# Full attention: rebalanced maximum/shift schedule, per-head-pair query loads, and reciprocals paced by score position

A Trainium2 kernel in raw Bass, reviewed for correctness before it was run.

## The reference

~~~python
import numpy as np
import jax
import jax.numpy as jnp
def _softmax(x, axis=-1):
    return jax.nn.softmax(x, axis=axis)
def _gelu(x):
    return jax.nn.gelu(x, approximate=True)
def _silu(x):
    return jax.nn.silu(x)
def _sigmoid(x):
    return jax.nn.sigmoid(x)
def _layernorm(x, axis=-1, eps=1e-5):
    m = jnp.mean(x, axis=axis, keepdims=True)
    v = jnp.var(x, axis=axis, keepdims=True)
    return (x - m) / jnp.sqrt(v + eps)
def _scatter_add(tgt, idx, src, axis=0):
    return tgt.at[idx].add(src)
def _segment_sum(src, seg, n):
    return jax.ops.segment_sum(src, seg, n)
kernel_name = 'mk_vit_tower_d1_tok_img256_03ee64'
def setup_inputs(seed: int = 0):
    np.random.seed(seed)
    _w = jnp.asarray
    def _rec_inputs():
        import jax
        import jax.numpy as jnp
        _rk = jax.random.key(seed)
        x = (-0.000209053 + 0.999977 * jax.random.normal(jax.random.fold_in(_rk, 1), (4, 256, 56, 56), jnp.float32))
        return x
    x = _rec_inputs()
    def _L0_tok_setup():
        import jax, jax.numpy as jnp
        import numpy as np
        B, EMB, HT, WD = (32, 256, 56, 56)
        NH, WS, SHIFTED = (8, 4, True)
        def _rel_indices(ws):
            coords = np.array([[i, j] for i in range(ws) for j in range(ws)])
            rel = coords[None, :, :] - coords[:, None, :] + ws - 1
            return jnp.asarray(rel)
        def _shift_masks(ws):
            m = np.zeros((ws * ws, ws * ws), np.float32)
            s = ws * (ws // 2)
            m[-s:, :-s] = -np.inf
            m[:-s, -s:] = -np.inf
            col = m.reshape(ws, ws, ws, ws).transpose(1, 0, 3, 2).reshape(ws * ws, ws * ws)
            return (jnp.asarray(m), jnp.asarray(col))
        key = jax.random.key(seed)
        ks = jax.random.split(key, 6)
        x = jax.random.normal(ks[0], (B, EMB, HT, WD), jnp.float32)
        s = 1.0 / np.sqrt(EMB)
        w1 = jax.random.uniform(ks[1], (3 * EMB, EMB), jnp.float32, -s, s)
        b1 = jax.random.uniform(ks[2], (3 * EMB,), jnp.float32, -s, s)
        w2 = jax.random.uniform(ks[3], (EMB, EMB), jnp.float32, -s, s)
        b2 = jax.random.uniform(ks[4], (EMB,), jnp.float32, -s, s)
        pos_emb = jax.random.normal(ks[5], (2 * WS - 1, 2 * WS - 1), jnp.float32)
        return {'x': x, 'w1': w1, 'b1': b1, 'w2': w2, 'b2': b2, 'pos_emb': pos_emb}
    _L0_tok_all = _L0_tok_setup()
    _L0_tok_in = {k: v for k, v in _L0_tok_all.items() if k in ('w1', 'b1', 'w2', 'b2', 'pos_emb', )}
    del _L0_tok_all
    def _L0_attn_setup():
        import jax, jax.numpy as jnp
        import numpy as np
        B, N, C, H = (4096, 64, 256, 8)
        key = jax.random.key(seed)
        ks = jax.random.split(key, 6)
        return {'x': jax.random.normal(ks[0], (B, N, C), dtype=jnp.float32), 'qkv_w': jax.random.normal(ks[1], (C, 3 * C), dtype=jnp.float32) * 0.02, 'qkv_b': jax.random.normal(ks[2], (3 * C,), dtype=jnp.float32) * 0.02, 'proj_w': jax.random.normal(ks[3], (C, C), dtype=jnp.float32) * 0.02, 'proj_b': jax.random.normal(ks[4], (C,), dtype=jnp.float32) * 0.02, 'rpb_table': jax.random.normal(ks[5], (2 * N - 1, H), dtype=jnp.float32) * 0.02}
    _L0_attn_all = _L0_attn_setup()
    _L0_attn_in = {k: v for k, v in _L0_attn_all.items() if k in ('qkv_w', 'qkv_b', 'proj_w', 'proj_b', 'rpb_table', )}
    del _L0_attn_all
    def _L0_ffn_setup():
        import jax, jax.numpy as jnp
        import numpy as np
        B, S, D = (8, 4096, 256)
        H = 4 * D
        CAPACITY = 0.5
        key = jax.random.key(seed)
        ks = jax.random.split(key, 6)
        x = jax.random.normal(ks[0], (B, S, D), dtype=jnp.float32)
        attention_mask = jnp.zeros((B, 1, 1, S), dtype=jnp.float32)
        wr = jax.random.normal(ks[1], (D, 1), dtype=jnp.float32) * 0.02
        br = jnp.zeros((1,), dtype=jnp.float32)
        w1 = jax.random.normal(ks[2], (D, H), dtype=jnp.float32) * 0.02
        b1 = jnp.zeros((H,), dtype=jnp.float32)
        w2 = jax.random.normal(ks[3], (H, D), dtype=jnp.float32) * 0.02
        b2 = jnp.zeros((D,), dtype=jnp.float32)
        return {'x': x, 'attention_mask': attention_mask, 'wr': wr, 'br': br, 'w1': w1, 'b1': b1, 'w2': w2, 'b2': b2}
    _L0_ffn_all = _L0_ffn_setup()
    _L0_ffn_in = {k: v for k, v in _L0_ffn_all.items() if k in ('attention_mask', 'wr', 'br', 'w1', 'b1', 'w2', 'b2', )}
    del _L0_ffn_all
    return {
        "x": x,
        "L0_tok_w1": _L0_tok_in["w1"],
        "L0_tok_b1": _L0_tok_in["b1"],
        "L0_tok_w2": _L0_tok_in["w2"],
        "L0_tok_b2": _L0_tok_in["b2"],
        "L0_tok_pos_emb": _L0_tok_in["pos_emb"],
        "L0_attn_qkv_w": _L0_attn_in["qkv_w"],
        "L0_attn_qkv_b": _L0_attn_in["qkv_b"],
        "L0_attn_proj_w": _L0_attn_in["proj_w"],
        "L0_attn_proj_b": _L0_attn_in["proj_b"],
        "L0_attn_rpb_table": _L0_attn_in["rpb_table"],
        "L0_ffn_attention_mask": _L0_ffn_in["attention_mask"],
        "L0_ffn_wr": _L0_ffn_in["wr"],
        "L0_ffn_br": _L0_ffn_in["br"],
        "L0_ffn_w1": _L0_ffn_in["w1"],
        "L0_ffn_b1": _L0_ffn_in["b1"],
        "L0_ffn_w2": _L0_ffn_in["w2"],
        "L0_ffn_b2": _L0_ffn_in["b2"],
    }
def reference(x, L0_tok_w1, L0_tok_b1, L0_tok_w2, L0_tok_b2, L0_tok_pos_emb, L0_attn_qkv_w, L0_attn_qkv_b, L0_attn_proj_w, L0_attn_proj_b, L0_attn_rpb_table, L0_ffn_attention_mask, L0_ffn_wr, L0_ffn_br, L0_ffn_w1, L0_ffn_b1, L0_ffn_w2, L0_ffn_b2):
    import jax
    import jax.numpy as jnp
    def _L0_tok_ref(x, w1, b1, w2, b2, pos_emb):
        import jax, jax.numpy as jnp
        import numpy as np
        B, EMB, HT, WD = (32, 256, 56, 56)
        NH, WS, SHIFTED = (8, 4, True)
        def _rel_indices(ws):
            coords = np.array([[i, j] for i in range(ws) for j in range(ws)])
            rel = coords[None, :, :] - coords[:, None, :] + ws - 1
            return jnp.asarray(rel)
        def _shift_masks(ws):
            m = np.zeros((ws * ws, ws * ws), np.float32)
            s = ws * (ws // 2)
            m[-s:, :-s] = -np.inf
            m[:-s, -s:] = -np.inf
            col = m.reshape(ws, ws, ws, ws).transpose(1, 0, 3, 2).reshape(ws * ws, ws * ws)
            return (jnp.asarray(m), jnp.asarray(col))
        b, c, ht, wd = x.shape
        ws, nh = (WS, NH)
        e = c // nh
        xt = x.reshape(b, c, ht * wd).transpose(0, 2, 1)
        qkv = xt @ w1.T + b1
        qkv = qkv.reshape(b, ht, wd, c, 3)
        if SHIFTED:
            qkv = jnp.roll(qkv, (-ws // 2, -ws // 2), axis=(1, 2))
        Wh, Ww = (ht // ws, wd // ws)
        qkv = qkv.reshape(b, Wh, ws, Ww, ws, e, nh, 3)
        qkv = qkv.transpose(0, 6, 1, 3, 2, 4, 5, 7).reshape(b, nh, Wh, Ww, ws * ws, e, 3)
        Q, K, V = (qkv[..., 0], qkv[..., 1], qkv[..., 2])
        scale = jnp.sqrt(jnp.float32(c / nh))
        wei = jnp.einsum('bhijpe,bhijqe->bhijpq', Q, K) / scale
        rel = _rel_indices(ws)
        wei = wei + pos_emb[rel[..., 0], rel[..., 1]]
        if SHIFTED:
            row_mask, col_mask = _shift_masks(ws)
            wei = wei.at[:, :, -1, :].add(row_mask)
            wei = wei.at[:, :, :, -1].add(col_mask)
        attn = jax.nn.softmax(wei, axis=-1)
        out = jnp.einsum('bhijpq,bhijqe->bhijpe', attn, V)
        out = out.reshape(b, nh, Wh, Ww, ws, ws, e)
        out = out.transpose(0, 2, 4, 3, 5, 1, 6).reshape(b, ht, wd, nh * e)
        out = out.reshape(b, ht * wd, c)
        return out @ w2.T + b2
    def _L0_attn_ref(x, qkv_w, qkv_b, proj_w, proj_b, rpb_table):
        import jax, jax.numpy as jnp
        import numpy as np
        B, N, C, H = (4096, 64, 256, 8)
        Bw, Nw, Cd = x.shape
        nh = rpb_table.shape[1]
        dh = Cd // nh
        scale = dh ** (-0.5)
        qkv = (x @ qkv_w + qkv_b).reshape(Bw, Nw, 3, nh, dh)
        q, k, v = (qkv[:, :, 0], qkv[:, :, 1], qkv[:, :, 2])
        attn = jnp.einsum('bnhd,bmhd->bhnm', q * scale, k)
        coords = jnp.arange(Nw)
        rel_idx = coords[:, None] - coords[None, :] + (Nw - 1)
        bias = jnp.transpose(rpb_table[rel_idx], (2, 0, 1))
        attn = jax.nn.softmax(attn + bias[None], axis=-1)
        out = jnp.einsum('bhnm,bmhd->bnhd', attn, v).reshape(Bw, Nw, Cd)
        return out @ proj_w + proj_b
    def _L0_ffn_ref(x, attention_mask, wr, br, w1, b1, w2, b2):
        import jax, jax.numpy as jnp
        import numpy as np
        B, S, D = (8, 4096, 256)
        H = 4 * D
        CAPACITY = 0.5
        b, s, d = x.shape
        weights = (jnp.einsum('bsd,do->bso', x, wr) + br)[..., 0]
        k = max(1, int(CAPACITY * s))
        kk = k - 1 if k > 1 else 1
        _, idx = jax.lax.top_k(weights, k)
        sel_idx = idx[:, :kk]
        sel = jnp.take_along_axis(x, sel_idx[:, :, None], axis=1)
        h = jax.nn.gelu(jnp.einsum('bkd,dh->bkh', sel, w1) + b1)
        y = jnp.einsum('bkh,hd->bkd', h, w2) + b2
        w_sel = jnp.take_along_axis(weights, sel_idx, axis=1)
        y = y * w_sel[..., None]
        batch_idx = jnp.arange(b)[:, None]
        processed = jnp.zeros_like(x).at[batch_idx, sel_idx].set(y)
        return processed + x
    h = _L0_tok_ref(x, L0_tok_w1, L0_tok_b1, L0_tok_w2, L0_tok_b2, L0_tok_pos_emb)
    h = h + _L0_attn_ref(_layernorm(h, axis=-1), L0_attn_qkv_w, L0_attn_qkv_b, L0_attn_proj_w, L0_attn_proj_b, L0_attn_rpb_table)
    h = h + _L0_ffn_ref(_layernorm(h, axis=-1), L0_ffn_attention_mask, L0_ffn_wr, L0_ffn_br, L0_ffn_w1, L0_ffn_b1, L0_ffn_w2, L0_ffn_b2)
    return h
_drawn_inputs = setup_inputs
def setup_inputs(seed=0):
    import zlib
    import numpy as np
    out = dict(_drawn_inputs(seed))
    spreads = {'L0_ffn_b1': (0.0, 0.8), 'L0_ffn_b2': (0.0, 0.341)}
    factors = {'L0_attn_rpb_table': 200.0}
    for name, (base, spread) in spreads.items():
        noise = np.random.default_rng([zlib.crc32(name.encode()), seed]).standard_normal(out[name].shape)
        drawn = base * np.exp(spread * noise) if base else spread * noise
        out[name] = jnp.asarray(drawn.astype(out[name].dtype))
    for name, factor in factors.items():
        out[name] = (out[name] * factor).astype(out[name].dtype)
    return out
~~~

## The kernel before

This version passed the check below.

Parts that the change does not touch are left out, as marked.

~~~python
from contextlib import ExitStack
import concourse.bass as bass
from concourse import mybir
ALU = mybir.AluOpType
ACT = mybir.ActivationFunctionType
AX = mybir.AxisListType
F32 = mybir.dt.float32
F32R = mybir.dt.float32r
B = 4
C = 256
CT = C // 128
SIDE = 56
N = SIDE * SIDE
NH = 8
DH = C // NH
WS = 4
GROUP = SIDE // 2 * WS
UNIT = 2 * GROUP
UNITS = B * N // UNIT
HALFROW = SIDE // 2
CH = 448
CHUNKS = B * N // CH
PER_IMAGE = N // CH
QT = 112
NQ = CH // QT
G = 2
HG = NH // G
FIRST = 64
KT = 1 + (N - FIRST) // 128
SLOTS = 5
STACK = 3 * DH
HID = 4 * C
HT = HID // 128
KEEP = max(1, N // 2) - 1
REL = 127
NEG = -1.0e30
EPS = 1e-5
def view(dram, offset, dims):
    return bass.AP(dram.tensor, offset, dims)
ONE = 1
# ... lines 41 to 48 left out
def setup_tables(nc, d):
    with ExitStack() as ctx:
        sb = lambda n, s, t=F32: ctx.enter_context(nc.sbuf_tensor(n, s, t))
        sem = lambda n: ctx.enter_context(nc.semaphore(n))
# ... lines 53 to 66 left out
        def _(sp):
# ... lines 68 to 82 left out
            for v in (1, 3):
                for off in (half * GROUP, half):
                    for part in (0, 28):
                        sp.dma_start(table(v, off + part * GROUP, [[GROUP, 28], [1, 28]]), d.negs).then_inc(masked, 16)
                        sp.dma_start(table(v, off + part * GROUP + 28, [[GROUP, 28], [1, 28]]),
                                     d.negs).then_inc(masked, 16)
# ... lines 89 to 125 left out
def window_attention(nc, d):
    with ExitStack() as ctx:
        sb = lambda n, s, t=F32: ctx.enter_context(nc.sbuf_tensor(n, s, t))
        ps = lambda n, s: ctx.enter_context(nc.psum_tensor(n, s, F32))
        sems = []
        def sem(name):
            sems.append(ctx.enter_context(nc.semaphore(name)))
# ... lines 133 to 165 left out
        JOBS = 2 * CT + 2
        SCALE = 1.0 / float(DH) ** 0.5
        @block.sync
        def _(sp):
# ... lines 170 to 176 left out
            for u in range(2):
                sp.dma_start(xT[u][:, :, :], d.x[u]).then_inc(x_in[u], 16)
            def pair(m, last_row):
                sp.wait_ge(logit_ready, ONE + 4 * m)
                for half in range(2):
# ... lines 182 to 222 left out
        def _(pe):
# ... lines 224 to 226 left out
            def project_qk(n, u, jobs):
                pe.wait_ge(x_in[u], ONE + 8 * (n - u) + 16)
                for job in jobs:
                    if job < 2:
                        pe.wait_ge(v_kept, ONE + 2 * n)
                    else:
                        pe.wait_ge(qk_kept, ONE + 2 * CT * n + job - 1)
                    for c in range(CT):
# ... lines 235 to 237 left out
            def project_v(n, u, half):
# ... lines 239 to 243 left out
                mm.then_inc(qkv_ready, 1)
            def scores(n, u, half):
                k = 2 * n + half
                pe.wait_ge(logit_ready, ONE + k)
                pe.wait_ge(qk_kept, ONE + 2 * CT * (n + 1))
                for c in range(CT):
                    for j in range(4):
                        rows = slice(32 * j, 32 * j + 32)
                        q = qk[u][rows, c, half * GROUP:(half + 1) * GROUP]
                        kk = qk[u][rows, CT + c, half * GROUP:(half + 1) * GROUP]
                        mm = nc.tensor.matmul(ps_s[:, j, c * GROUP:(c + 1) * GROUP], q, kk, start=True, stop=True)
                mm.then_inc(s_ready, 1)
# ... lines 256 to 263 left out
            def weigh(n, u, half):
# ... lines 265 to 267 left out
                for c in range(CT):
                    for j in range(4):
                        nc.tensor.matmul(ps_t[32 * j:32 * j + 32, 0, c * GROUP:(c + 1) * GROUP],
                                         v[u][:, half, (4 * c + j) * DH:(4 * c + j + 1) * DH],
                                         probT[half][:, 2 * j + c, :], start=True, stop=True)
                for c in range(CT):
# ... lines 274 to 277 left out
            def unit(n, u, more):
                scores(n, u, 1)
                if more:
                    project_qk(n + 1, 1 - u, range(2 * CT - 1))
# ... lines 282 to 289 left out
                if more:
                    scores(n + 1, 1 - u, 0)
                weigh(n, u, 1)
            project_qk(0, 0, range(2 * CT))
            project_v(0, 0, 0)
            project_v(0, 0, 1)
            scores(0, 0, 0)
            with pe.Fori(0, UNITS // 2 - 1) as m:
                unit(2 * m, 0, True)
# ... lines 299 to 302 left out
        def _(dve):
            dve.wait_ge(consts_in, ONE + 16 * (3 + 2 * CT))
            def logits(n, u, half):
                k = 2 * n + half
                dve.wait_ge(s_ready, ONE + k + 1)
                if u:
                    dve.wait_ge(odd_in, ONE + 16 * CT * (n + 1))
                table = (tab_odd if u else tab)[:, half, :, :].rearrange("p c k -> p (c k)")
                table = table.unsqueeze(1).broadcast_to([GROUP, 4, CT * GROUP])
                nc.vector.scalar_tensor_tensor(
# ... lines 313 to 315 left out
                dve.wait_ge(logit_ready, ONE + k + 1)
                nc.vector.tensor_reduce(top[half][:, :], logit[half][:, :, :], AX.X, ALU.max).then_inc(top_ready, 1)
            def keep_v(n, u):
                for half in range(2):
# ... lines 320 to 393 left out
def project_qkv(nc, d):
    with ExitStack() as ctx:
        sb = lambda n, s, t=F32: ctx.enter_context(nc.sbuf_tensor(n, s, t))
        ps = lambda n, s: ctx.enter_context(nc.psum_tensor(n, s, F32))
        sems = []
        def sem(name):
            sems.append(ctx.enter_context(nc.semaphore(name)))
# ... lines 401 to 437 left out
        QK = 2 * CT
        SCALE = float(DH) ** -0.5
        @block.sync
        def _(sp):
# ... lines 442 to 450 left out
            def stores(m):
                sp.wait_ge(h_kept, ONE + 2 * m + 2)
                sp.dma_start(d.h1[m], h1[:, :, :]).then_inc(h_out, 16)
                for job in range(QK):
                    sp.wait_ge(hi_ready, ONE + QK * m + job + 1)
                    sp.dma_start((d.q, d.k)[job // CT][job % CT, 0][:, bass.ds(m * CH, CH)], hi[job % 2][:, :].bitcast(F32)).then_inc(parts_out[job % 2], 16)
                    sp.wait_ge(lo_ready, ONE + QK * m + job + 1)
                    sp.dma_start((d.q, d.k)[job // CT][job % CT, 1][:, bass.ds(m * CH, CH)], lo[job % 2][:, :].bitcast(F32)).then_inc(parts_out[job % 2], 16)
                sp.wait_ge(v_kept, ONE + 2 * m + 2)
                sp.dma_start(d.v[m].rearrange("(i p) c -> p i c", p=QT), v[:, :, :]).then_inc(v_out, 16)
# ... lines 461 to 595 left out
            keep_v(CHUNKS - 1)
        @block.scalar
        def _(act):
            def keep_xT(m):
                act.wait_ge(v_ready, ONE + 2 * m)
                for c in range(CT):
                    act.wait_ge(xT_ready, ONE + CT * m + c + 1)
                    nc.scalar.activation(xnT[:, c, :], ps_x[:, c, 0:CH], ACT.Copy).then_inc(xT_kept, 1)
            def keep(m):
                for job in range(QK):
                    act.wait_ge(q_ready, ONE + QK * m + job + 1)
                    act.wait_ge(lo_ready, ONE + QK * m + job - job % 2)
                    nc.scalar.activation(full[job % 2][:, :], ps_q[:, job % 2, 0:CH], ACT.Identity,
                                         bias=bias_col[:, job:job + 1],
                                         scale=SCALE if job < CT else 1.0).then_inc(full_ready, 1)
            act.wait_ge(bias_set, ONE + 1)
            keep_xT(0)
            with act.Fori(0, CHUNKS - 1) as m:
                keep(m)
                keep_xT(m + 1)
            keep(CHUNKS - 1)
BLK = 128
AHEAD = 5 * BLK
PHASES = B * G
GROUP_BLOCKS = [range(-(-7 * s // 2), -(-7 * (s + 1) // 2)) for s in range(PER_IMAGE)]
TILE_BLOCK = [7 * s // 2 for s in range(PER_IMAGE)]
MAX_EACH = HG * PER_IMAGE
SPILLS = [10, 16, 10, 16, 10, 16, 10]
TURN_AFTER = 4
SUM_TILES = [(1, 2, 3, 4)] + [(t, t + 1, t + 2) for t in range(5, 23, 3)] + [(23, 24)]
def max_entries():
    entries, ends = [], []
    for s, blocks in enumerate(GROUP_BLOCKS):
        entries += [("max", s, blocks[0], j, c) for j in range(HG) for c in range(PER_IMAGE)]
        for p in range(2):
            entries += [("max", s, r, j, c) for r in blocks[1:] for j in (2 * p, 2 * p + 1) for c in range(PER_IMAGE)]
            entries.append(("turn", s, p))
    for e in [e for e in entries if e[0] == "turn"]:
        at = entries.index(e)
        entries.remove(e)
        entries.insert(min(len(entries), at + TURN_AFTER), e)
    maxes, need = 0, [MAX_EACH * (blocks[-1] + 1) + spill for blocks, spill in zip(GROUP_BLOCKS, SPILLS)]
    need[-1] -= SPILLS[-1]
    for n, e in enumerate(entries):
        maxes += e[0] == "max"
        if maxes == need[len(ends)] and (n + 1 == len(entries) or entries[n + 1][0] == "max"):
            ends.append(n + 1)
    begins = [SPILLS[-1]] + ends[:-1]
    slots = [[(e, 0) for e in range(a, z)] for a, z in zip(begins, ends)]
    slots[-1] += [(e, 1) for e in range(SPILLS[-1])]
    return entries, slots
def full_attention(nc, d):
    with ExitStack() as ctx:
        sb = lambda n, s, t=F32: ctx.enter_context(nc.sbuf_tensor(n, s, t))
        ps = lambda n, s: ctx.enter_context(nc.psum_tensor(n, s, F32))
        sems = []
        def sem(name):
            sems.append(ctx.enter_context(nc.semaphore(name)))
            return sems[-1]
        keys = [sb(f"keys{u}", [STACK + 1, HG, N], F32R) for u in range(2)]
        queries = [sb(f"queries{u}", [STACK + 1, HG, AHEAD], F32R) for u in range(2)]
        values = [sb(f"values{u}", [128, KT, HG * DH]) for u in range(2)]
        corner_hi = sb("corner_hi3", [128, HG, BLK], F32R)
        corner_lo = sb("corner_lo3", [128, HG, BLK], F32R)
# ... lines 660 to 662 left out
        ident_r = sb("ident_r", [128, 128], F32R)
        ones = sb("ones3", [128, 2, DH])
        tops = sb("tops", [BLK, HG, 4, PER_IMAGE])
        shift = sb("shift", [BLK, 2, KT, 2])
# ... lines 667 to 669 left out
        SB = 3
        MB = 3
# ... lines 672 to 680 left out
        k_in = [[sem(f"k_in{u}_{j}") for j in range(HG)] for u in range(2)]
        v_in, q_in = [sem(f"v_in{u}") for u in range(2)], [sem(f"q_in{u}") for u in range(2)]
        corner_in, ahead_in = sem("corner_in3"), sem("ahead_in")
        shift_in = [sem(f"shift_in{p}") for p in range(2)]
        o_kept, den_kept, recip_done, out_ready = sem("o_kept3"), sem("den_kept"), sem("recip_done"), sem("out_ready")
        out_out = [sem(f"out_out{u}") for u in range(2)]
        HALVES = PER_IMAGE * PHASES
        TILES = HG * KT
        SUMS = len(SUM_TILES)
        D_ITEMS = SUMS + 1
        BEHIND = SLOTS - 1
        RECIPS = 8
        NORMALIZE_AT = 21
        ROUND = G * PER_IMAGE
        entries, slots = max_entries()
        ENTRIES = len(entries)
        assert ENTRIES % MB == 0
        ADDS = [len(tiles) - 1 for tiles in SUM_TILES]
        ADDS_HALF = sum(ADDS)
        start_counts(nc, sems, {tile_used: BEHIND})
        block = ctx.enter_context(nc.Block())
        class Half:
            def __init__(self, n, k):
                q, r = divmod(k, ROUND)
                self.h = n * ROUND + k
                self.hm = r
# ... lines 707 to 711 left out
                self.v = r % 2
                self.has_before = not (n is FIRST_ROUND and k == 0)
                self.has_next = not (n is FIRST_ROUND and k == HALVES - 1)
        FIRST_ROUND = 0
        def halves(engine, half):
# ... lines 717 to 722 left out
        def after(x):
# ... lines 724 to 726 left out
            n.p = x.p + int(wraps)
            n.b = x.b + int(wraps and x.g == 1)
            return n
        def last_phase(x):
            return isinstance(x.h, int) and x.h >= HALVES - PER_IMAGE
        def score_bank(hm, i):
            return (i + hm) % SB
        def bank_before(hm, i):
            if i >= SB:
                return i - SB + 1
            before = (hm - 1) % ROUND
            return max(k for k in range(TILES) if score_bank(before, k) == score_bank(hm, i)) + 1 - TILES
        def keys_of(t):
            return (0, FIRST) if t == 0 else (FIRST + 128 * (t - 1), 128)
        def entry_of_turn(s, p):
            return entries.index(("turn", s, p))
        def added(t):
            n = 0
            for tiles, adds in zip(SUM_TILES, ADDS):
                if t in tiles:
                    return n + max(1, tiles.index(t))
                n += adds
        @block.sync
        def _(sp):
            def load_keys(x, j):
                for row, part in ((0, 0), (DH, 1), (2 * DH, 0)):
                    sp.dma_start(keys[x.u][row:row + DH, j, :].bitcast(F32),
                                 d.k[x.g, part, j * DH:(j + 1) * DH, bass.ds(x.b * N, N)]).then_inc(k_in[x.u][j], 16)
            def load_values(x):
                cols = slice(x.g * HG * DH, (x.g + 1) * HG * DH)
                sp.dma_start(values[x.u][0:FIRST, 0, :], d.v_rows[x.b, 0:FIRST, cols]).then_inc(v_in[x.u], 16)
                sp.dma_start(values[x.u][:, 1:KT, :],
                             d.v_rows[x.b, FIRST:N, cols].rearrange("(t p) c -> p t c", p=128)).then_inc(v_in[x.u], 16)
            def load_queries(x):
                at = BLK * TILE_BLOCK[x.s]
                w = min(AHEAD, N - at)
                for row, part in ((0, 0), (DH, 0), (2 * DH, 1)):
                    sp.dma_start(queries[x.v][row:row + DH, :, 0:w].bitcast(F32),
                                 d.q[x.g, part, :, bass.ds(x.b * N + at, w)].rearrange("(j d) n -> d j n", j=HG)
                                 ).then_inc(q_in[x.v], 16)
            def load_ahead(x):
                for row, part in ((0, 0), (DH, 0), (2 * DH, 1)):
                    sp.dma_start(queries[1 - x.v][row:row + DH, :, 4 * BLK:5 * BLK].bitcast(F32),
                                 d.q[x.g, part, :, bass.ds(x.b * N, BLK)].rearrange("(j d) n -> d j n", j=HG)
                                 ).then_inc(ahead_in, 16)
            def load_corner(x):
                sp.dma_start(corner_hi[:, :, :].bitcast(F32), d.corner[x.g, :, 0]).then_inc(corner_in, 16)
                sp.dma_start(corner_lo[:, :, :].bitcast(F32), d.corner[x.g, :, 1]).then_inc(corner_in, 16)
            def shifts(x, p):
                sp.wait_ge(m_used, ONE + ENTRIES * x.p + entry_of_turn(x.s, p) + 1)
                for j in range(2):
                    sp.dma_start(queries[x.v][STACK:STACK + 1, 2 * p + j, 0:4 * BLK].bitcast(F32),
                                 shift_rows[p][j:8:2, :].bitcast(F32)).then_inc(shift_in[p], 16)
            def store(x):
                sp.wait_ge(out_ready, ONE + x.h + 1)
                sp.dma_start(d.a2[G * PER_IMAGE * x.b + G * x.s + x.g], out[x.v][:, :]).then_inc(out_out[x.v], 16)
            def half(x):
                y = after(x)
                if x.has_next:
                    sp.wait_ge(s_ready, ONE + TILES * x.h)
                    load_queries(y)
                    if y.s == PER_IMAGE - 1 and not last_phase(y):
                        load_ahead(after(y))
                    more = not last_phase(x)
                    if more and x.s < HG:
                        load_keys(phase_after(x), x.s)
                    if more and x.s == 1:
                        load_corner(phase_after(x))
                    if more and x.s == HG:
                        load_values(phase_after(x))
                    shifts(y, 0)
                if x.has_before:
                    store(half_before(x))
                if x.has_next:
# ... lines 801 to 823 left out
        def _(pool):
# ... lines 825 to 835 left out
            def normalize(h, v):
                pool.wait_ge(recip_done, ONE + RECIPS * (h + 1))
                nc.gpsimd.tensor_tensor(out[v][:, :], out[v][:, :], den[:, :], ALU.mult).then_inc(out_ready, 1)
            def half(x):
                n = 0
                for k, tiles in enumerate(SUM_TILES):
                    if x.has_before or k > 1:
                        pool.wait_ge(d_used, ONE + x.h * D_ITEMS + (k if k > 1 else k - 1))
                    for before, t in zip(tiles, tiles[1:]):
                        pool.wait_ge(exp_done, ONE + x.h * TILES + HG * (t + 1))
                        left = prob[:, before % SLOTS, :, :]
                        if before != tiles[0]:
# ... lines 848 to 851 left out
                        n += 1
                        if t == NORMALIZE_AT and x.has_before:
                            normalize(x.h - 1, 1 - x.v)
            half(Half(FIRST_ROUND, 0))
# ... lines 856 to 863 left out
        def _(pe):
            pe.wait_ge(idr_set, ONE + 1)
            def score(x, t, j):
                at, k = keys_of(t)
                i = HG * t + j
                if t == 0 and j % 2 == 0:
                    pe.wait_ge(shift_in[j // 2], ONE + 32 * (x.h + 1))
                if x.has_before or i >= SB:
                    pe.wait_ge(exp_done, ONE + x.h * TILES + bank_before(x.hm, i))
                o = ps_s[0:k, score_bank(x.hm, i), :]
                last = t == KT - 1 and x.s == 0
                own = (CH * x.s) % BLK
                mm = nc.tensor.matmul(o[:, 0:CH], keys[x.u][:, j, at:at + k], queries[x.v][:, j, own:own + CH],
                                      start=True, stop=not last, skip_group_check=last)
                if last:
                    for part in (corner_hi, corner_lo):
                        mm = nc.tensor.matmul(o[:, 0:BLK], ident_r[:, :], part[:, j, :],
                                              start=False, stop=part is corner_lo, skip_group_check=True)
                mm.then_inc(s_ready, 1)
            def weigh(x, t):
                pe.wait_ge(exp_done, ONE + x.h * TILES + HG * (t + 1))
                if t == 0:
                    pe.wait_ge(o_kept, ONE + x.h)
                    if x.s == 0:
                        pe.wait_ge(v_in[x.u], ONE + 32 * (x.b + 1))
                for j in range(HG):
                    mm = nc.tensor.matmul(ps_o[j * DH:(j + 1) * DH, 0:CH], values[x.u][:, t, j * DH:(j + 1) * DH],
                                          prob[:, t % SLOTS, j, :], start=(t == 0), stop=(t == KT - 1))
                mm.then_inc(tile_used, 1)
            def total(x, k):
                if k == 0:
                    pe.wait_ge(den_kept, ONE + x.h)
                else:
                    pe.wait_ge(summed, ONE + x.h * ADDS_HALF + sum(ADDS[:k]))
                for j in range(HG):
                    moving = prob[:, 0, j, :] if k == 0 else tile_sum[(k - 1) % 2][:, j, :]
                    mm = nc.tensor.matmul(ps_d[j * DH:(j + 1) * DH, 0:CH], ones[:, int(k > 0), :], moving,
                                          start=(k == 0), stop=(k == SUMS))
                mm.then_inc(d_used, 1)
            def fill(y, e, next_phase):
                kind, group, *what = entries[e]
                p = y.p + next_phase
                if not (isinstance(p, int) and p == 0 and e < MB):
                    pe.wait_ge(m_used, ONE + ENTRIES * p + e - MB + 1)
                if kind == "turn":
                    pair, = what
                    pe.wait_ge(shift_ready, ONE + 2 * PER_IMAGE * p + 2 * group + pair + 1)
                    base = TILE_BLOCK[group]
                    nc.tensor.transpose(ps_m[0:8, e % MB, 0:BLK],
                                        shift[:, pair, base:base + 4, :].rearrange("q b j -> q (b j)"),
                                        ident[:, :]).then_inc(m_ready, 1)
                    return
                r, j, c = what
                u, v = (y.u + next_phase) % 2, (y.v + group + PER_IMAGE * next_phase - y.s) % 2
                very_first = isinstance(p, int) and p == 0 and group == 0
                ahead = r == GROUP_BLOCKS[group][0] and not very_first
                if group == 0 and r == 0 and c == 0:
                    pe.wait_ge(k_in[u][j], ONE + 48 * (y.b + int(next_phase and y.g == 1) + 1))
                    if j == 0 and not very_first:
                        pe.wait_ge(ahead_in, ONE + 48 * p)
                if j == 0 and c == 0 and r == (0 if very_first else GROUP_BLOCKS[group][1]):
                    pe.wait_ge(q_in[v], ONE + 24 * (y.h - y.v) + 48)
                tile = queries[1 - v if ahead else v]
                at = 4 * BLK if ahead else BLK * (r - TILE_BLOCK[group])
                rows = min(BLK, N - BLK * r)
                corner = r == 0 and c == PER_IMAGE - 1
                if corner and j == 0:
                    pe.wait_ge(corner_in, ONE + 32 * (p + 1))
                o = ps_m[0:rows, e % MB, :]
                mm = nc.tensor.matmul(o[:, 0:CH], tile[0:STACK, j, at:at + rows], keys[u][0:STACK, j, c * CH:(c + 1) * CH],
                                      start=True, stop=not corner, skip_group_check=corner)
                if corner:
                    mm = nc.tensor.matmul(o[:, CH - BLK:CH], corner_hi[:, j, :], ident_r[:, :],
                                          start=False, stop=True, skip_group_check=True)
                mm.then_inc(m_ready, 1)
            bursts = {i: [] for i in range(TILES)}
            for t in range(0, KT, 2):
                i = HG * min(t + 2, KT) + 3
                bursts[i % TILES] += [(weigh, k, i >= TILES) for k in range(t, min(t + 2, KT))]
            bursts[HG * 4 + 3].append((total, 0, False))
            for k, tiles in enumerate(SUM_TILES):
                i = HG * tiles[-1] + 15
                while not bursts[i % TILES]:
                    i += 1
                bursts[i % TILES].append((total, k + 1, i >= TILES))
            for i in bursts:
                bursts[i].sort(key=lambda item: not item[2])
            def half(x):
                y = after(x)
                slot = [(e, n) for e, n in slots[y.s] if not (n and last_phase(y))] if x.has_next else []
                done = 0
                for i in range(TILES):
                    score(x, i // HG, i % HG)
                    while done < len(slot) and (done + 1) * TILES <= (i + 1) * len(slot):
                        fill(y, *slot[done])
                        done += 1
                    for what, k, of_before in bursts[i]:
                        if not of_before:
                            what(x, k)
                        elif x.has_before:
                            what(before(x), k)
            def before(x):
# ... lines 966 to 974 left out
            weigh(end, KT - 1)
            for i in range(TILES):
                for what, k, of_before in bursts[i]:
                    if of_before and what is total:
                        total(end, k)
        @block.scalar
        def _(act):
# ... lines 982 to 985 left out
            def half(x):
                for t in range(KT):
                    at, k = keys_of(t)
                    act.wait_ge(tile_used, ONE + x.h * KT + t)
                    if t > SLOTS:
                        act.wait_ge(summed, ONE + x.h * ADDS_HALF + added(t - SLOTS))
                    elif t == SLOTS:
                        act.wait_ge(d_used, ONE + x.h * D_ITEMS + 1)
                    elif x.has_before:
                        act.wait_ge(summed, ONE + (x.h - 1) * ADDS_HALF + added(t + KT - SLOTS))
                    for j in range(HG):
                        i = HG * t + j
                        act.wait_ge(s_ready, ONE + x.h * TILES + i + 1)
                        nc.scalar.activation(prob[0:k, t % SLOTS, j, :], ps_s[0:k, score_bank(x.hm, i), 0:CH],
                                             ACT.Exp).then_inc(exp_done, 1)
                    if t == 3 and x.has_before:
                        keep_den(x.h - 1)
            halves(act, half)
            keep_den(HALVES - 1)
        @block.vector
        def _(dve):
            def take(y, e, next_phase):
                kind, group, *what = entries[e]
                p = y.p + next_phase
                dve.wait_ge(m_ready, ONE + ENTRIES * p + e + 1)
                if kind == "turn":
                    pair, = what
                    dve.wait_ge(shift_in[pair], ONE + 32 * y.h)
                    nc.vector.tensor_copy(shift_rows[pair][:, :], ps_m[0:8, e % MB, 0:BLK]).then_inc(m_used, 1)
                    return
                r, j, c = what
                blocks = GROUP_BLOCKS[group]
                rows = min(BLK, N - BLK * r)
                nc.vector.tensor_reduce(tops[0:rows, j, r - blocks[0], c:c + 1], ps_m[0:rows, e % MB, 0:CH],
                                        AX.X, ALU.max).then_inc(m_used, 1)
                if r == blocks[-1] and j % 2 == 1 and c == PER_IMAGE - 1:
                    pair = slice(j - 1, j + 1)
                    dve.wait_ge(m_used, ONE + ENTRIES * p + e + 1)
                    nc.vector.tensor_reduce(shift[:, j // 2, blocks[0]:blocks[-1] + 1, :].rearrange("q b j -> q j b"),
                                            tops[:, pair, 0:len(blocks), :],
                                            AX.X, ALU.max, negate=True).then_inc(shift_ready, 1)
            def keep_out(h, v):
                dve.wait_ge(tile_used, ONE + BEHIND + KT * (h + 1))
                dve.wait_ge(out_out[v], ONE + 8 * (h - v))
                nc.vector.tensor_copy(out[v][:, :], ps_o[:, 0:CH]).then_inc(o_kept, 1)
            def recip(h, piece):
                w = CH // RECIPS
                if piece == 0:
                    dve.wait_ge(den_kept, ONE + h + 1)
                nc.vector.reciprocal(den[:, piece * w:(piece + 1) * w],
                                     den[:, piece * w:(piece + 1) * w]).then_inc(recip_done, 1)
            FIRST_RECIP, RECIP_STEP, KEEP_AT = 24, 6, 4
            def half(x):
                y = after(x)
                slot = [(e, n) for e, n in slots[y.s] if not (n and last_phase(y))] if x.has_next else []
                for at in range(max(len(slot), FIRST_RECIP + RECIP_STEP * RECIPS)):
                    if at == KEEP_AT * int(x.has_next) and x.has_before:
                        keep_out(x.h - 1, 1 - x.v)
                    if at < len(slot):
                        take(y, *slot[at])
                    piece, off = divmod(at - FIRST_RECIP, RECIP_STEP)
                    if off == 0 and 0 <= piece < RECIPS and x.has_before:
                        recip(x.h - 1, piece)
            nc.vector.memset(tops[:, :, :, :], 0.0).then_inc(tops_set, 1)
            nc.vector.memset(shift[:, :, :, :], 0.0).then_inc(tops_set, 1)
            nc.vector.memset(ones[0:FIRST, 0, :], 1.0).then_inc(ones_set, 1)
            nc.vector.memset(ones[FIRST:128, 0, :], 0.0).then_inc(ones_set, 1)
            for u in range(2):
                nc.vector.memset(values[u][FIRST:128, 0, :], 0.0).then_inc(ones_set, 1)
            nc.vector.memset(prob[FIRST:128, 0, :, :], 0.0).then_inc(ones_set, 1)
            dve.wait_ge(tops_set, ONE + 2)
            for e in range(slots[0][-1][0] + 1):
                take(Half(FIRST_ROUND, 0), e, 0)
            halves(dve, half)
            end = HALVES - 1
            keep_out(end, end % 2)
            for piece in range(RECIPS):
                recip(end, piece)
def gated_ffn(nc, d):
    with ExitStack() as outer:
        osb = lambda n, s, t=F32: outer.enter_context(nc.sbuf_tensor(n, s, t))
        xnT = osb("xnT4", [128, CHUNKS, CT, CH])
        gate = osb("gate", [QT, B, PER_IMAGE * NQ])
        project_out(nc, d, xnT, gate)
        ffn(nc, d, xnT, gate)
def project_out(nc, d, xnT, gate):
    with ExitStack() as ctx:
        sb = lambda n, s, t=F32: ctx.enter_context(nc.sbuf_tensor(n, s, t))
        ps = lambda n, s: ctx.enter_context(nc.psum_tensor(n, s, F32))
        sems = []
        def sem(name):
            sems.append(ctx.enter_context(nc.semaphore(name)))
# ... lines 1078 to 1210 left out
        def _(dve):
# ... lines 1212 to 1246 left out
            with dve.Fori(0, CHUNKS // 2) as m2:
                for i in range(2):
                    m = 2 * m2 + i
                    norm(m, i, flat[:, bass.ds(m * NQ, NQ)])
def ffn(nc, d, xnT, gate):
    with ExitStack() as ctx:
        sb = lambda n, s, t=F32: ctx.enter_context(nc.sbuf_tensor(n, s, t))
        ps = lambda n, s: ctx.enter_context(nc.psum_tensor(n, s, F32))
        sems = []
        def sem(name):
            sems.append(ctx.enter_context(nc.semaphore(name)))
            return sems[-1]
        TILES = N // QT
# ... lines 1260 to 1262 left out
        b_down = sb("b_down", [QT, C])
        row = [sb(f"gate_row{i}", [QT, N]) for i in range(2)]
        own = sb("own", [QT, TILES])
        hits = sb("hits", [QT, 2, N], mybir.dt.bfloat16)
        ties = sb("ties", [QT, 2, QT], mybir.dt.bfloat16)
        count = sb("count", [QT, TILES, 4])
        rank = sb("rank", [QT, TILES])
        kept = sb("kept", [QT, TILES])
        earlier = sb("earlier", [QT, QT])
        base = [sb(f"base5{i}", [QT, NQ, C]) for i in range(3)]
        coefs = [sb(f"coefs{i}", [QT, TILES]) for i in range(2)]
        hT = sb("hT", [128, HT, CH])
        y = sb("y", [QT, NQ, C])
# ... lines 1276 to 1287 left out
        OPS = 4 * TILES - 2
        BUFFER = [j % 2 for j in range(PER_IMAGE - 1)] + [2]
        USES = [BUFFER.count(i) for i in range(3)]
        @block.sync
        def _(sp):
            sp.dma_start(row[0][:, :], view(d.gate, 0, [[0, QT], [1, N]])).then_inc(row_in[0], 16)
            sp.dma_start(w_up[:, :, :], d.w_up.rearrange("(t p) n -> p t n", p=128)).then_inc(consts_in, 16)
            sp.dma_start(w_down[:, :, :], d.w_down.rearrange("(t p) n -> p t n", p=128)).then_inc(consts_in, 16)
            sp.dma_start(b_up[:, :], d.b_up.rearrange("(t p) -> p t", p=128),
                         allow_slow_non_contiguous=True).then_inc(consts_in, 16)
            sp.dma_start(b_down[:, :], view(d.b_down, 0, [[0, QT], [1, C]])).then_inc(consts_in, 16)
            sp.dma_start(row[1][:, :], view(d.gate, N, [[0, QT], [1, N]])).then_inc(row_in[1], 16)
            def load(m, i):
                sp.dma_start(base[i][:, :, :], d.base[m]).then_inc(base_in[i], 16)
# ... lines 1302 to 1312 left out
            for b in range(B):
                if 2 <= b + 1 < B:
                    sp.wait_ge(counted, ONE + OPS * b)
                    sp.dma_start(row[(b + 1) % 2][:, :], view(d.gate, (b + 1) * N, [[0, QT], [1, N]])
                                 ).then_inc(row_in[(b + 1) % 2], 16)
                image(b, b == B - 1)
# ... lines 1319 to 1326 left out
        def _(pe):
            pe.wait_ge(consts_in, ONE + 64)
            def up(m, t):
                if t < 4:
                    pe.wait_ge(h_kept, ONE + HT * m)
                else:
                    pe.wait_ge(h_kept, ONE + HT * m + t - 3)
                for c in range(CT):
# ... lines 1335 to 1359 left out
        def _(dve):
# ... lines 1361 to 1364 left out
            def compare(b, i):
                a, z = i * QT, (i + 1) * QT
                mine = own[:, i:i + 1]
                gates = row[b % 2]
                def tally(lo, hi, op, slot):
                    nc.vector.tensor_scalar(hits[:, i % 2, lo:hi], gates[:, lo:hi], mine, 0.0, op, ALU.add,
                                            accum_out=count[:, i, slot:slot + 1]).then_inc(counted, 1)
                if i > 1:
                    dve.wait_ge(counted, ONE + OPS * b + 4 * (i - 1) - 1)
                elif b > 0:
                    dve.wait_ge(ranked, ONE + b)
                if i > 0:
                    tally(0, a, ALU.is_ge, 0)
                if i < TILES - 1:
                    tally(z, N, ALU.is_gt, 1)
                tally(a, z, ALU.is_gt, 2)
# ... lines 1381 to 1408 left out
            take_own(0)
            for i in range(TILES):
                compare(0, i)
            settle(0)
# ... lines 1413 to 1424 left out
def vit_tower(nc, d):
    def scratch(name, shape, dt=F32):
        return nc.dram_tensor(name, shape, dt, kind="Internal").ap()
# ... lines 1428 to 1445 left out
def kernel(**inputs):
# ... lines 1447 to 1454 left out
    x = rolled(rolled(np.asarray(inputs["x"]), 2), 3)
    w1 = np.asarray(inputs["L0_tok_w1"]).reshape(DH, NH, 3, C)
    arrays = {
        "x": x.reshape(B, CT, 128, SIDE // WS, WS, 2, HALFROW).transpose(0, 3, 2, 1, 5, 4, 6).reshape(
# ... lines 1459 to 1479 left out
    for name, a in arrays.items():
        a = np.ascontiguousarray(a)
        launch[f"in_{name}"] = a
        ap = nc.dram_tensor(f"in_{name}", a.shape, mb.dt.from_np(a.dtype), kind="ExternalInput").ap()
        d.__dict__[name] = ap
    d.out = nc.dram_tensor("out", (CHUNKS, CH, C), F32, kind="ExternalOutput").ap()
# ... lines 1486 to 1489 left out
~~~

## The change

The change evens out the per-half work of the shift pass in `full_attention`. `SPILLS` moves more maxima of the next group into short halves, and `TURN_AFTER` brings each transpose one entry closer. Query loads are split by head pair, so the tensor engine can start the first pair's maxima once that pair's three row blocks have landed. The reciprocal pieces are placed at fixed fractions of the score stream instead of at fixed entry numbers, so they keep pace with slots of any length.

~~~diff
--- before.py
+++ after.py
@@ -619,10 +619,10 @@
 PHASES = B * G
 GROUP_BLOCKS = [range(-(-7 * s // 2), -(-7 * (s + 1) // 2)) for s in range(PER_IMAGE)]
 TILE_BLOCK = [7 * s // 2 for s in range(PER_IMAGE)]
 MAX_EACH = HG * PER_IMAGE
-SPILLS = [10, 16, 10, 16, 10, 16, 10]
-TURN_AFTER = 4
+SPILLS = [10, 22, 10, 22, 10, 22, 16]
+TURN_AFTER = 3
 SUM_TILES = [(1, 2, 3, 4)] + [(t, t + 1, t + 2) for t in range(5, 23, 3)] + [(23, 24)]
 def max_entries():
     entries, ends = [], []
     for s, blocks in enumerate(GROUP_BLOCKS):
@@ -759,12 +759,14 @@
                              d.v_rows[x.b, FIRST:N, cols].rearrange("(t p) c -> p t c", p=128)).then_inc(v_in[x.u], 16)
             def load_queries(x):
                 at = BLK * TILE_BLOCK[x.s]
                 w = min(AHEAD, N - at)
-                for row, part in ((0, 0), (DH, 0), (2 * DH, 1)):
-                    sp.dma_start(queries[x.v][row:row + DH, :, 0:w].bitcast(F32),
-                                 d.q[x.g, part, :, bass.ds(x.b * N + at, w)].rearrange("(j d) n -> d j n", j=HG)
-                                 ).then_inc(q_in[x.v], 16)
+                for pair in range(2):
+                    rows = slice(2 * pair * DH, 2 * (pair + 1) * DH)
+                    for row, part in ((0, 0), (DH, 0), (2 * DH, 1)):
+                        sp.dma_start(queries[x.v][row:row + DH, 2 * pair:2 * pair + 2, 0:w].bitcast(F32),
+                                     d.q[x.g, part, rows, bass.ds(x.b * N + at, w)].rearrange("(j d) n -> d j n", j=2)
+                                     ).then_inc(q_in[x.v], 16)
             def load_ahead(x):
                 for row, part in ((0, 0), (DH, 0), (2 * DH, 1)):
                     sp.dma_start(queries[1 - x.v][row:row + DH, :, 4 * BLK:5 * BLK].bitcast(F32),
                                  d.q[x.g, part, :, bass.ds(x.b * N, BLK)].rearrange("(j d) n -> d j n", j=HG)
@@ -920,10 +922,10 @@
                 if group == 0 and r == 0 and c == 0:
                     pe.wait_ge(k_in[u][j], ONE + 48 * (y.b + int(next_phase and y.g == 1) + 1))
                     if j == 0 and not very_first:
                         pe.wait_ge(ahead_in, ONE + 48 * p)
-                if j == 0 and c == 0 and r == (0 if very_first else GROUP_BLOCKS[group][1]):
-                    pe.wait_ge(q_in[v], ONE + 24 * (y.h - y.v) + 48)
+                if j % 2 == 0 and c == 0 and r == (0 if very_first else GROUP_BLOCKS[group][1]):
+                    pe.wait_ge(q_in[v], ONE + 48 * (y.h - y.v) + 48 * (1 + j // 2))
                 tile = queries[1 - v if ahead else v]
                 at = 4 * BLK if ahead else BLK * (r - TILE_BLOCK[group])
                 rows = min(BLK, N - BLK * r)
                 corner = r == 0 and c == PER_IMAGE - 1
@@ -1033,20 +1035,22 @@
                 if piece == 0:
                     dve.wait_ge(den_kept, ONE + h + 1)
                 nc.vector.reciprocal(den[:, piece * w:(piece + 1) * w],
                                      den[:, piece * w:(piece + 1) * w]).then_inc(recip_done, 1)
-            FIRST_RECIP, RECIP_STEP, KEEP_AT = 24, 6, 4
+            KEEP_AT = 4
+            RECIP_SCORES = [2 * HG * (k + 3) + HG for k in range(RECIPS)]
             def half(x):
                 y = after(x)
                 slot = [(e, n) for e, n in slots[y.s] if not (n and last_phase(y))] if x.has_next else []
-                for at in range(max(len(slot), FIRST_RECIP + RECIP_STEP * RECIPS)):
+                pieces = [scores * len(slot) // TILES for scores in RECIP_SCORES]
+                for at in range(len(slot) + 1):
                     if at == KEEP_AT * int(x.has_next) and x.has_before:
                         keep_out(x.h - 1, 1 - x.v)
+                    for piece in range(RECIPS):
+                        if at == pieces[piece] and x.has_before:
+                            recip(x.h - 1, piece)
                     if at < len(slot):
                         take(y, *slot[at])
-                    piece, off = divmod(at - FIRST_RECIP, RECIP_STEP)
-                    if off == 0 and 0 <= piece < RECIPS and x.has_before:
-                        recip(x.h - 1, piece)
             nc.vector.memset(tops[:, :, :, :], 0.0).then_inc(tops_set, 1)
             nc.vector.memset(shift[:, :, :, :], 0.0).then_inc(tops_set, 1)
             nc.vector.memset(ones[0:FIRST, 0, :], 1.0).then_inc(ones_set, 1)
             nc.vector.memset(ones[FIRST:128, 0, :], 0.0).then_inc(ones_set, 1)
~~~

## The check

The check is the build for the chip, then a run in the instruction-level simulator with its race detector on. The run must end, and the outputs must be finite and agree with the reference within bounds. The ways it can end:

A. it passes
B. a data race: two accesses to the same memory (SBUF, PSUM or DRAM) that nothing orders, a PSUM bank conflict among them
C. a semaphore race: a wait that different increments can meet, or an increment or clear that is not ordered with a wait and can change what the wait sees
D. deadlock or hang: instructions wait on each other for ever, whether the build finds the cycle, the simulator stops, or the run times out
E. NaN or inf turns up in an output or on the way
F. wrong values: finite, but they differ from the reference by more than the check allows
G. a read of memory that was never written or still holds another tile's data, or an access out of bounds
H. the build refuses the kernel: no space, an operand or instruction that the hardware rules do not allow, or a check of the builder such as low-precision accumulation
I. the chip stops the program with an error

## The review, before the run

**Entry lists and slots.** `MAX_EACH` is 28 and there are 700 maxima and 14 turns. `ENTRIES` stays 714, which is divisible by `MB` = 3. The `need` values become 122, 218, 318, 414, 514, 610 and 700, giving slot lengths 108, 98, 102, 98, 102, 98 and 108. The largest spill is 22, below 28, so spilled entries come only from a group's first block. That block reads the "ahead" columns, already loaded. Turn (s,1) falls three entries into the next group, inside slot s. `entry_of_turn` and the `32 * y.h` wait in `take` therefore keep their meaning.

**Next-phase spill of 16.** It reaches heads 0 to 2 and the corner for heads 0 and 1. `load_keys` runs at x.s = 0 to 3 and `load_corner` at x.s = 1. The spill runs during x.s = 5, behind the `k_in`, `ahead_in` and `corner_in` waits. Safe.

**PSUM ring `ps_m`.** A turn at e needs `m_used` for e - 3, and its last maximum is now e - 4 (adjacent at the end of a phase). DVE takes entries in order, so no cycle forms.

**Reciprocals.** `RECIP_SCORES` is 28, 36, ..., 84 and `TILES` is 100, so every piece lands below `len(slot)` and is issued once. In the last half the slot is empty, all pieces are 0, and `range(len(slot) + 1)` still runs `keep_out` and then eight pieces. Piece 0 sits at position 25 to 30, after what `den_kept` needs (`total` in the burst at i = 11, then `keep_den` after t = 3). Piece 7 at about 84% precedes `NORMALIZE_AT` = 21. ACT needs the later additions only in the next half. No deadlock found.

**Query load shapes.** `rows` is 64 channels, split as j = 2, d = 32, into `queries[...][row:row + DH, 2 * pair:2 * pair + 2, 0:w]`. Source and destination agree. Reuse of the buffer is still held by `sp.wait_ge(s_ready, ONE + TILES * x.h)`.

**Query semaphore.** Each load now issues six DMAs, three for pair 0 and three for pair 1. All of them do `.then_inc(q_in[x.v], 16)`, and SP waits for nothing between them. The total is 96 per load, and each `q_in[v]` is used every second half, so the base `48 * (y.h - y.v)` is right. For j = 2 the wait is base + 96, the full count, and is sound.

For j = 0 the wait is base + 48 while up to 96 increments are in flight on the same semaphore. It is meant to say that the three pair-0 DMAs have landed, but the count does not identify them. Each DMA posts its 16 in pieces from several engines. Five pair-0 and pair-1 transfers can supply 48 while the sixth, say the `2 * DH` rows of pair 0, is still writing.

The Trainium skill's "DMA: Bandwidth & Descriptors" page says that completion is not FIFO per issuing engine. It also says that two in-flight DMAs sharing a semaphore can satisfy an earlier threshold early, and it asks for one semaphore per in-flight slot. Issuing all six from SP is therefore no defence.

The read behind this wait is `tile[0:STACK, j, at:at + rows]` for j = 0 and 1. Outside the very first group, nothing else orders it after the pair-0 writes, because the j = 2 wait comes only after all pair-0 maxima of that group. In the very first group the j = 0 wait is 48 of 96 too, so the fault is exposed at once.

Visible code elsewhere keeps to full counts or separate semaphores. `k_in` has one per head, `shift_in` one per pair, and `odd_in` is awaited in full for both halves. The old `q_in` wait was also full: 48 of 48.

**Numerics.** The operations and their operands are unchanged; only order and timing move. If the simulator happens to finish the DMAs in issue order, the values would be right, so a detector report is likelier than a wrong output.

The place that deserves least trust is `pe.wait_ge(q_in[v], ONE + 48 * (y.h - y.v) + 48 * (1 + j // 2))` at j = 0. A data-race report on `queries` is the second reading of the same fault.

Chances: A 14%, B 9%, C 70%, D 3%, E 1%, F 1%, G 1%, H 1%, I 0%.

Forecast: C

## The result

The version failed with a semaphore race.

~~~text
SemaphoreRace: PE (I-3818) waits for semaphore $186 q_in1 >= 49, which can be met by SP (I-2128) (incremented it to 17), SP (I-2129) (incremented it to 33), SP (I-2130) (incremented it to 49) and also by SP (I-2131) (incremented it to 65), SP (I-2132) (incremented it to 81), SP (I-2133) (incremented it to 97): on hardware the wait may pass after either.
~~~

## The repair

A later version passed the same check. Against the failing version:

~~~diff
--- before.py
+++ after.py
@@ -673,19 +673,20 @@
         ps_m = ps("ps_m", [128, MB, 512])
         ps_o = ps("ps_o", [128, 512])
         ps_d = ps("ps_d", [128, 512])
         s_ready, exp_done, tile_used, d_used, summed = (
             sem("s_ready3"), sem("exp_done"), sem("tile_used"), sem("d_used"), sem("summed"))
         m_ready, m_used, shift_ready = sem("m_ready"), sem("m_used"), sem("shift_ready")
         id_zero, id_set, idr_set, ones_set, rows_set, tops_set = (
             sem("id_zero3"), sem("id_set3"), sem("idr_set"), sem("ones_set3"), sem("rows_set"), sem("tops_set"))
         k_in = [[sem(f"k_in{u}_{j}") for j in range(HG)] for u in range(2)]
-        v_in, q_in = [sem(f"v_in{u}") for u in range(2)], [sem(f"q_in{u}") for u in range(2)]
+        v_in = [sem(f"v_in{u}") for u in range(2)]
+        q_in = [[sem(f"q_in{v}_{pair}") for pair in range(2)] for v in range(2)]
         corner_in, ahead_in = sem("corner_in3"), sem("ahead_in")
         shift_in = [sem(f"shift_in{p}") for p in range(2)]
         o_kept, den_kept, recip_done, out_ready = sem("o_kept3"), sem("den_kept"), sem("recip_done"), sem("out_ready")
         out_out = [sem(f"out_out{u}") for u in range(2)]
         HALVES = PER_IMAGE * PHASES
         TILES = HG * KT
         SUMS = len(SUM_TILES)
         D_ITEMS = SUMS + 1
         BEHIND = SLOTS - 1
@@ -759,19 +760,19 @@
                              d.v_rows[x.b, FIRST:N, cols].rearrange("(t p) c -> p t c", p=128)).then_inc(v_in[x.u], 16)
             def load_queries(x):
                 at = BLK * TILE_BLOCK[x.s]
                 w = min(AHEAD, N - at)
                 for pair in range(2):
                     rows = slice(2 * pair * DH, 2 * (pair + 1) * DH)
                     for row, part in ((0, 0), (DH, 0), (2 * DH, 1)):
                         sp.dma_start(queries[x.v][row:row + DH, 2 * pair:2 * pair + 2, 0:w].bitcast(F32),
                                      d.q[x.g, part, rows, bass.ds(x.b * N + at, w)].rearrange("(j d) n -> d j n", j=2)
-                                     ).then_inc(q_in[x.v], 16)
+                                     ).then_inc(q_in[x.v][pair], 16)
             def load_ahead(x):
                 for row, part in ((0, 0), (DH, 0), (2 * DH, 1)):
                     sp.dma_start(queries[1 - x.v][row:row + DH, :, 4 * BLK:5 * BLK].bitcast(F32),
                                  d.q[x.g, part, :, bass.ds(x.b * N, BLK)].rearrange("(j d) n -> d j n", j=HG)
                                  ).then_inc(ahead_in, 16)
             def load_corner(x):
                 sp.dma_start(corner_hi[:, :, :].bitcast(F32), d.corner[x.g, :, 0]).then_inc(corner_in, 16)
                 sp.dma_start(corner_lo[:, :, :].bitcast(F32), d.corner[x.g, :, 1]).then_inc(corner_in, 16)
             def shifts(x, p):
@@ -918,19 +919,19 @@
                 r, j, c = what
                 u, v = (y.u + next_phase) % 2, (y.v + group + PER_IMAGE * next_phase - y.s) % 2
                 very_first = isinstance(p, int) and p == 0 and group == 0
                 ahead = r == GROUP_BLOCKS[group][0] and not very_first
                 if group == 0 and r == 0 and c == 0:
                     pe.wait_ge(k_in[u][j], ONE + 48 * (y.b + int(next_phase and y.g == 1) + 1))
                     if j == 0 and not very_first:
                         pe.wait_ge(ahead_in, ONE + 48 * p)
                 if j % 2 == 0 and c == 0 and r == (0 if very_first else GROUP_BLOCKS[group][1]):
-                    pe.wait_ge(q_in[v], ONE + 48 * (y.h - y.v) + 48 * (1 + j // 2))
+                    pe.wait_ge(q_in[v][j // 2], ONE + 24 * (y.h - y.v) + 48)
                 tile = queries[1 - v if ahead else v]
                 at = 4 * BLK if ahead else BLK * (r - TILE_BLOCK[group])
                 rows = min(BLK, N - BLK * r)
                 corner = r == 0 and c == PER_IMAGE - 1
                 if corner and j == 0:
                     pe.wait_ge(corner_in, ONE + 32 * (p + 1))
                 o = ps_m[0:rows, e % MB, :]
                 mm = nc.tensor.matmul(o[:, 0:CH], tile[0:STACK, j, at:at + rows], keys[u][0:STACK, j, c * CH:(c + 1) * CH],
                                       start=True, stop=not corner, skip_group_check=corner)
~~~

## Why

**The fault.** `load_queries` puts six DMAs on one semaphore. The three of pair 0 come first and the three of pair 1 follow, and all end in `.then_inc(q_in[x.v], 16)`. SP waits for nothing between them. PE then tries to tell the pairs apart by value:

`pe.wait_ge(q_in[v], ONE + 48 * (y.h - y.v) + 48 * (1 + j // 2))`

**The arithmetic of the message.** The counts start at `ONE`, which is 1.

- The first load into `queries[1]` takes `q_in1` to 17, 33 and 49 with pair 0, then to 65, 81 and 97 with pair 1. These are the six increments that the tool lists, I-2128 to I-2133.
- A threshold of 49 on `q_in1` needs `y.h - y.v` = 0 and `j` = 0. The awaited block, `GROUP_BLOCKS[group][1]`, is never spilled, so `v` equals `y.v` and `y.h` is 1.
- That is entry ("max", 1, 5, 0, 0), because `GROUP_BLOCKS[1]` is blocks 4 to 6. PE fills it during half 0.

The wait means "pair 0 has landed". All six DMAs can be in flight together and each adds 16, so pieces of both pairs can make up the 48. The value 49 means that pair 0 has landed only if no piece of pair 1 counts before its three DMAs finish, and nothing enforces that. The tool says so: the wait may be met by the first three increments "and also by" the last three.

The `j` = 2 wait is for 97, the full count of that load, and is not the one reported. The earlier kernel had three DMAs per load and waited for all 48, so it had no partial count.

**The repair.**

- `q_in = [[sem(f"q_in{v}_{pair}") for pair in range(2)] for v in range(2)]` gives each buffer and pair its own semaphore.
- `.then_inc(q_in[x.v][pair], 16)` puts only that pair's three DMAs on it.
- `pe.wait_ge(q_in[v][j // 2], ONE + 24 * (y.h - y.v) + 48)` fits the new count. Each buffer is loaded every second half and a load adds 48, so the base grows by 24 per half. The wait is for the whole count of one load.

This cures the fault and does not merely silence the check: no DMA of pair 1 can add to what the `j` = 0 wait reads. The next load of the same buffer cannot add early either. SP first waits for `s_ready` at `ONE + TILES * x.h`, which PE reaches only after the scores of the half that uses this load, and so after this wait.

The repair leaves `SPILLS`, `TURN_AFTER`, `RECIP_SCORES` and the split of the load into six DMAs as they were. The repaired version passed with them, so none of them fails by itself.

**Not settled.** The message names only `q_in1`. The first group's wait on `q_in0` has the same form and comes earlier in PE's program, yet it is not the one reported; the start of SP's program is left out, so the reason is not shown. The run also does not show whether the simulated values would have come out wrong.

## On a chip

Yes, it can do harm. By the Trainium skill's "DMA: Bandwidth & Descriptors", a DMA runs on up to 16 engines that finish independently, and two DMAs in flight on one semaphore let a threshold pass before the earlier one has landed; stale reads from this were observed on trn2. Here the matmuls of heads 0 and 1 could then read old or half-written `queries`, giving wrong maxima with no error. Those maxima become the softmax shift, which the division by the sums takes out again, so an output would go wrong chiefly where the exponentials then overflow or vanish. These consequences follow from the code and were not run on a chip.

## The review in hindsight

The review forecast C and named the line that the tool reported. The deciding step was to set the threshold against what can be in flight: "For j = 0 the wait is base + 48 while up to 96 increments are in flight on the same semaphore." It also looked for anything that orders the six DMAs, found that SP waits for nothing between them, and refused to count issue order as such. Comparing with the old wait, "48 of 48", showed that the change had introduced the partial count.

One sentence claims more than the evidence bears: "In the very first group the j = 0 wait is 48 of 96 too, so the fault is exposed at once." The arithmetic holds for `q_in0`, but the report is for `q_in1`, whose wait at 49 belongs to the second half's group. The lines that open SP's program are left out, so what precedes the first `q_in0` wait could not be read. The forecast did not depend on it.

## What to carry to other kernels

When a load is split into parts so that a consumer can start early, give each separately awaited part its own semaphore. For every wait on a DMA semaphore, add up all increments that can have been issued on it by then, earlier trips included; a threshold below that total does not by itself say which DMA has landed, even if one engine issued them all in order. After the split, recompute the per-trip base from the increments that each semaphore now receives.
